# A change to a kernel

A Trainium2 kernel in raw Bass. Each change is traced through the code before it is run; then its result is given, and at the end why.

## The inputs

The reference program's inputs, by name, type and shape:

~~~text
x: float32 [16, 256, 128]
ctx_768: float32 [16, 64, 96]
mask_1x1xSxS2_bk0: bool [1, 1, 256, 64]
g_xattn: float32 [4]
g_ffn: float32 [4]
L0_xattn_Wq: float32 [128, 512]
L0_xattn_Wk: float32 [96, 512]
L0_xattn_Wv: float32 [96, 512]
L0_xattn_Wo: float32 [512, 128]
L0_xattn_bo: float32 [128]
L0_ffn_gate_w: float32 [8, 128]
L0_ffn_down_w: float32 [8, 64, 128]
L0_ffn_down_b: float32 [8, 64]
L0_ffn_up_w: float32 [8, 128, 64]
L0_ffn_up_b: float32 [8, 128]
L1_xattn_wq: float32 [128, 128]
L1_xattn_bq: float32 [128]
L1_xattn_wk: float32 [96, 128]
L1_xattn_bk: float32 [128]
L1_xattn_wv: float32 [96, 128]
L1_xattn_bv: float32 [128]
L1_xattn_wo: float32 [128, 128]
L1_xattn_bo: float32 [128]
L1_ffn_router_w: float32 [128, 8]
L1_ffn_router_b: float32 [8]
L1_ffn_we_gate: float32 [8, 128, 128]
L1_ffn_we_up: float32 [8, 128, 128]
L1_ffn_we_down: float32 [8, 128, 128]
L2_xattn_Wq: float32 [128, 1024]
L2_xattn_Wk: float32 [96, 1024]
L2_xattn_Wv: float32 [96, 1024]
L2_xattn_Wo: float32 [1024, 128]
L2_xattn_bo: float32 [128]
L2_ffn_gate_w: float32 [8, 128]
L2_ffn_gate_bias: float32 [8]
L2_ffn_w1: float32 [8, 128, 128]
L2_ffn_w3: float32 [8, 128, 128]
L2_ffn_w2: float32 [8, 128, 128]
L2_ffn_sw1: float32 [256, 128]
L2_ffn_sw3: float32 [256, 128]
L2_ffn_sw2: float32 [128, 256]
L3_xattn_ln_gamma: float32 [128]
L3_xattn_ln_beta: float32 [128]
L3_xattn_Wq: float32 [128, 1024]
L3_xattn_Wkv: float32 [96, 2048]
L3_xattn_Wo: float32 [1024, 128]
L3_xattn_bo: float32 [128]
L3_ffn_clip_x: float32 [1]
L3_ffn_clip_down: float32 [1]
L3_ffn_w_gate: float32 [352, 128]
L3_ffn_w_up: float32 [352, 128]
L3_ffn_w_down: float32 [128, 352]
~~~

## The kernel

This version passes the check below. Parts that the changes do not touch are left out, as marked.

~~~python
from collections import namedtuple
from contextlib import ExitStack
import concourse.bass as bass
from concourse import mybir
F32 = mybir.dt.float32
BF16 = mybir.dt.bfloat16
F32R = mybir.dt.float32r
U8 = mybir.dt.uint8
I32 = mybir.dt.int32
ALU = mybir.AluOpType
ACT = mybir.ActivationFunctionType
AX = mybir.AxisListType
ds = bass.ds
P = 128
BATCHES = 16
SEQ = 256
# ... lines 17 to 19 left out
TILES = BATCHES * SEQ // P
BANK = 512
GROUPS = TILES // 4
# ... lines 23 to 30 left out
class Layer:
    def __init__(self, l, H, dh, K, before):
# ... lines 33 to 35 left out
        self.tile0 = TILES * l
        self.half0 = TILES * sum(b.halves for b in before)
# ... lines 38 to 42 left out
ATTN = []
for _l, (_heads, _dh, _rows) in enumerate([(8, 64, DC), (16, 8, DC + 1), (16, 64, DC), (16, 64, DC)]):
    ATTN.append(Layer(_l, _heads, _dh, _rows, ATTN[:]))
FIRST, LAST = -5, 36
NORM_STEPS = TILES + 5
DRAIN = range(TILES - 2, TILES + 3)
# ... lines 49 to 54 stand in the diff
SLOT = 2 * P
CAP = SPARSE * P + SLOT
SLOTS = 2 * SPARSE * P // SLOT + EXPERTS - 1
# ... lines 58 to 67 left out
SORTED = EXPERTS * CAP + (EXPERTS - 1) * SLOT
# ... lines 69 to 80 left out
DENSE = {l: dense_steps(l) for l in (1, 2)}
def part(l, last):
    return [d for d in DENSE[l] if (d.g == GROUPS - 1 and (l == 2 or d.e >= 4)) == last]
# ... lines 84 to 87 left out
def tile(l, n):
    return n if l < 2 else (n + SPARSE * (l - 1)) % TILES
# ... lines 90 to 93 left out
class Signals:
    def __init__(self, sem):
# ... lines 96 to 144 left out
        self.turned_evac = sem("turned_evac")
# ... lines 146 to 173 left out
        self.router_evac = sem("router_evac")
# ... lines 175 to 200 left out
        self.route_step = sem("route_step")
        self.x_split = sem("x_split")
        self.w_split = sem("w_split")
        self.gu_done = sem("gu_done")
# ... lines 205 to 207 left out
        self.acc_done = sem("acc_done")
# ... lines 209 to 233 left out
def opening(step):
    for t in OPENING:
        step(t, t % 4, t // 4)
def beside(step, t, between):
    step(t, t % 4, t // 4, between)
def steps(eng, step):
    for t in range(OPENING[-1] + 1, 4):
        step(t, t % 4, t // 4)
    with eng.Fori(1, 6) as i:
        for r in range(4):
# ... lines 244 to 252 stand in the diff
    k, u = (t - 12) // RG, (t - 12) % RG
    return k if u == RANK_PHASE[l] and 0 <= k < 3 else None
# ... lines 255 to 267 left out
def flamingo_program(nc, io):
    with ExitStack() as ctx:
# ... lines 270 to 275 left out
        S = [ps("S0", [P, 1024]), ps("S1", [P, 1024])]
        PT = ps("PT", [P, 1024])
        GV = ps("GV", [P, BANK])
        OX = ps("OX", [P, BANK])
        halves = lambda t: (t[:, 0:BANK], t[:, BANK:2 * BANK])
        m_banks = [halves(PT), halves(S[0])]
        n_banks = [(GV[:, :], OX[:, :]), halves(S[1])]
        x = sb("x", [P, TILES, D])
        xnT_wide = sb("xnT", [P, SPARSE + TILES * P])
# ... lines 285 to 300 left out
        ident_bf = sb("ident_bf", [P, P], BF16)
        ones = sb("ones", [P, P])
# ... lines 303 to 355 left out
        lg = sb("lg", [P, TILES, 8])
        ra = sb("ra", [P, TILES, 8])
        rb = sb("rb", [P, TILES, 8])
        oh1 = sb("oh1", [P, TILES, 8])
        oh2 = sb("oh2", [P, TILES, 8])
        m1 = sb("m1", [P, TILES])
        m2 = sb("m2", [P, TILES])
        r1 = sb("r1", [P, TILES])
        r2 = sb("r2", [P, TILES])
        xn2T = ra[:, :, :].rearrange("p t e -> p (t e)").rearrange("p (n t) -> p n t", n=2)
        gate = sb("gate", [P, RG, 8])
        tri = sb("tri", [P, P], BF16)
        ones_bf = sb("ones_bf", [P, P], BF16)
        base_row = sb("base_row", [1, RG, 8])
        slot_row = sb("slot_row", [8, 32])
        picked_bf = sb("picked_bf", [P, RG, 8], BF16)
        seen = sb("seen", [P, 4, 8], BF16)
        w_second = sb("w_second", [P, 3, RG])
        slots_of = sb("slots_of", [8, 3, 32])
        slots_bf = sb("slots_bf", [8, 32], BF16)
        slot_f = sb("slot_f", [1, 4, 32])
# ... lines 377 to 397 left out
        ys = arena[:, 7168:8192].rearrange("p (n q d) -> p n q d", n=Y_RING, q=2)
        x_sorted = nc.dram_tensor("x_sorted", (SORTED, ROW), F32, kind="Internal").ap()
# ... lines 400 to 405 stand in the diff
        q_max = sb("q_max", [P, 8])
        q_inv = sb("q_inv", [P, 8])
# ... lines 408 to 431 left out
        k0 = {1: 0, 2: len(DENSE[1])}
# ... lines 433 to 440 left out
        def _(sp):
# ... lines 442 to 466 left out
            attention_weights(ATTN[0])
# ... lines 468 to 494 left out
            attention_weights(ATTN[1])
# ... lines 496 to 502 left out
            attention_weights(ATTN[2])
# ... lines 504 to 542 left out
        def _(pool):
            pool.memset(ident[:, :], 0.0).then_inc(s.consts_made, 1)
            pool.memset(ones[:, :], 1.0).then_inc(s.consts_made, 1)
# ... lines 546 to 559 left out
            pool.tensor_copy(ident_bf[:, :], ident[:, :]).then_inc(s.consts2, 1)
# ... lines 561 to 564 left out
            def rank_constants():
                pool.memset(ones_bf[:, :], 1.0).then_inc(s.rank_consts, 1)
                pool.memset(row_d[:, :], 1.0).then_inc(s.rank_consts, 1)
                pool.memset(seen[:, :, :], 0.0).then_inc(s.rank_consts, 1)
                pool.iota(base_row[:, :, :], pattern=[[0, RG], [CAP, 8]], base=0, channel_multiplier=0,
                          allow_small_or_imprecise_dtypes=True).then_inc(s.rank_consts, 1)
                pool.iota(slot_row[:, :], pattern=[[1, 32]], base=0, channel_multiplier=0,
# ... lines 572 to 576 left out
                pool.tensor_copy(tri[:, :], row_d[:, :]).then_inc(s.rank_consts, 1)
            def scatter(l, k, v, which=(0, 1)):
                a = ATTN[l]
                if v == 0 and 0 in which:
                    if l == 1 and k == 0:
                        pool.wait_ge(s.filled, 2 * FILLS * 16)
                    done(pool, s.slot_y, SLOTS * (l - 1) - 1)
                    pool.wait_ge(s.xn2_done, a.tile0 + RG * k + RG)
                    pool.wait_ge(s.route_step, PICK0[l] + PICK_OPS[l] * k + TAILED[l])
                    pool.wait_ge(s.pos_step, POS_OPS * (3 * (l - 1) + k + 1))
                if v == 4 and 0 in which:
                    pool.wait_ge(s.scattered1, 16 * (SPARSE * (l - 1) + RG * k + RG))
                    pool.tensor_copy(token_rows[l][:, RG * k:RG * k + RG, D:ROW], w_second[:, k, :].unsqueeze(2)).then_inc(s.second_tail, 1)
                    pool.wait_ge(s.second_tail, 3 * (l - 1) + k + 1)
                pick, sm = v // 4, (s.scattered1, s.scattered2)[v // 4]
                for n in (RG * k + 2 * (v % 4) + w for w in which):
                    pool.indirect_dma_start(x_sorted, bass.IndirectOffsetOnAxis(ap=pos[l][:, pick, n:n + 1], axis=0),
                                            token_rows[l][:, n, :], None).then_inc(sm, 16)
# ... lines 595 to 604 left out
            def attention(a):
                def deviations(t, r):
                    first, second = is_tile(t + 4), is_tile(t - 1)
                    if first:
# ... lines 609 to 611 left out
                    if not first and not second:
                        return
                    kinds = slice(0 if first else 1, 2 if second else 1)
# ... lines 615 to 618 left out
                    else:
                        if first:
# ... lines 621 to 623 left out
                        pool.wait_ge(s.rstd_step, NORM_STEPS * 3 + min(t + 5, TILES) + max(t, 0))
                    pool.tensor_tensor(inverse[:, r, kinds, 1], inverse[:, r, kinds, 0], neg_half[:, :].to_broadcast(wide), ALU.pow).then_inc(s.rstd_done, 1)
                def step(t, r, i, between=None):
# ... lines 627 to 638 left out
                    if a.l in (1, 2) and t >= SCATTER_FROM[a.l]:
                        scatter(a.l, (t - SCATTER_FROM[a.l]) // 8, (t - SCATTER_FROM[a.l]) % 8, (0,))
# ... lines 641 to 656 left out
                    if chunks and 0 <= t + 2 < chunks:
# ... lines 658 to 660 left out
                        if a.l == 2:
                            pool.wait_ge(s.gu_done, k0[2])
# ... lines 663 to 668 left out
                            gather_second(a.l - 1, t + 2)
                    if a.l == 1 and t in (32, 35):
# ... lines 671 to 679 stand in the diff
            def split(high, low, src, sm, n):
                pool.tensor_copy(high, src).then_inc(sm, 1)
                pool.wait_ge(sm, n + 1)
                pool.tensor_tensor(low, src, high.bitcast(F32), ALU.subtract).then_inc(sm, 1)
            def split_tokens(l, g):
                par = g % 2
                pool.wait_ge(s.xT2_evac, TILES * l + 4 * g + 4)
                split(xh[:, par, :], xl[:, par, :], xnT[:, g * BANK:g * BANK + BANK], s.x_split, splits_before(l, g) - 2)
# ... lines 688 to 710 left out
            step = attention(ATTN[0])
            opening(step)
            steps(pool, step)
            pool.wait_ge(s.g_done, ATTN[1].gfill0)
            pool.wait_ge(s.attn_w_loaded, W_LOADS[1])
            pool.tensor_copy(wq1, wq_in[:, 0:P]).then_inc(s.wq1_copied, 1)
            pool.wait_ge(s.out_done, TILES)
# ... lines 718 to 728 left out
            pool.wait_ge(s.m_evac, ATTN[2].mn0)
            step = attention(ATTN[1])
            opening(step)
            straight(step)
            for v in range(8):
                pool.wait_ge(s.gu_done, v + 1)
                scatter(1, 2, v)
            slots(1)
            step = attention(ATTN[2])
# ... lines 738 to 748 stand in the diff
            step = attention(ATTN[3])
            opening(step)
            straight(step)
# ... lines 752 to 767 left out
        def _(act):
# ... lines 769 to 776 left out
            def prep(a, between=None):
                K = a.K
                if between:
                    between()
# ... lines 781 to 812 left out
            def attention(a):
                routed, rt0 = a.l in (1, 2), TILES * (a.l - 1)
                def step(t, r, i, between=None):
# ... lines 816 to 828 left out
                    if is_tile(n):
# ... lines 830 to 834 left out
                        if a.l == 3:
                            act.activation(dst, OX[:, 0:P], ACT.Identity, scale=ln_g[:, :], bias=ln_b[:, :]).then_inc(s.xT_evac, 1)
                        else:
                            act.activation(dst, OX[:, 0:P], ACT.Copy).then_inc(s.xT_evac, 1)
                    n = t - 3
                    if is_tile(n):
                        done(act, s.xT2_done, a.tile0 + n)
                        dst = xn2T[:, (r + 1) % 2, :] if a.l == 1 and n < SPARSE else xnT[:, ds(n * P, P)]
                        act.activation(dst, OX[:, P:2 * P], ACT.Copy, accum_out=token_sum[:, ds(n, 1)] if a.l == 0 else None).then_inc(s.xT2_evac, 1)
                    if routed and is_tile(t - 4):
                        done(act, s.router_done, rt0 + t - 4)
                        act.activation(lg[:, ds(t - 4, 1), :].rearrange("p a e -> p (a e)"), OX[:, 3 * P:3 * P + 8],
                                       ACT.Copy).then_inc(s.router_evac, 1)
                    if routed and ranked(a.l, t) is not None:
# ... lines 849 to 851 left out
                        act.activation(rk.rearrange("p t e -> p (t e)"), OX[:, 3 * P + 8:3 * P + 72], ACT.Copy).then_inc(s.rank_evac, 1)
# ... lines 853 to 885 left out
                    if is_tile(n):
                        for k in range(a.halves):
                            done(act, s.turned, a.half0 + a.halves * n + k)
                            if not a.small:
                                done(act, s.out_done, a.tile0 + n - 2)
                            act.activation(pT[:, r % 2, BANK * k:BANK * k + BANK], PT[:, BANK * k:BANK * k + BANK],
                                           ACT.Copy).then_inc(s.turned_evac, 1)
# ... lines 893 to 896 left out
                    if between:
                        between()
# ... lines 899 to 906 left out
            prep(ATTN[0], gates)
            step = attention(ATTN[0])
# ... lines 909 to 915 left out
            act.activation(w0T[:, :, :].rearrange("p a b -> p (a b)"), PT[0:8, 0:3 * BATCHES], ACT.Copy).then_inc(s.f0_T_evac, 1)
            act.wait_ge(s.f0_cols, 1)
            act.activation(w0col[:, :, :].rearrange("p a b -> p (a b)"), PT[:, BANK:BANK + 2 * BATCHES], ACT.Copy).then_inc(s.f0_cols_evac, 1)
            act.activation(table[:, :], eps[:, :], ACT.Gelu).then_inc(s.table_warm, 1)
            step1 = attention(ATTN[1])
# ... lines 921 to 931 left out
            def fold_evac(a, n):
# ... lines 933 to 936 left out
                for e in range(2):
# ... lines 938 to 944 stand in the diff
                    act.activation(silu[:, d.k % 2, :], S[0][:, BANK * (d.k % 2):BANK * (d.k % 2) + BANK], ACT.Silu).then_inc(s.silu_done, 1)
                def high(j):
                    J = SLOTS * (l - 1) + j
# ... lines 948 to 955 stand in the diff
                high(0)
                high(1)
                for j in range(SLOTS):
                    J = SLOTS * (l - 1) + j
                    act.wait_ge(s.slot_gu, J + 1)
                    done(act, s.slot_hid, J - 2)
                    act.activation(slot_silu[:, j % 2, :], slot_bank(j)[:, 0:SLOT], ACT.Silu).then_inc(s.slot_silu, 1)
                    if j + 2 < SLOTS:
                        high(j + 2)
                last = part(l, True)
                one(last[0])
                for n, d in enumerate(last):
                    def next_one():
                        if n + 1 < len(last):
                            one(last[n + 1])
                    if d.e in OPENING_EXPERT[l]:
                        beside(step, OPENING_EXPERT[l][d.e], next_one)
                    else:
                        next_one()
# ... lines 975 to 983 stand in the diff
                act.activation(wq3[:, q, :, :].rearrange("p c n -> p (c n)"), S[q % 2][:, 0:384], ACT.Copy).then_inc(s.q_evac, 1)
# ... lines 985 to 997 left out
            def silu_of(g, c):
                done(act, s.gu3_done, 3 * g + c)
                done(act, s.h3_done, 3 * (g - 1) + c)
                src = S[0][:, BANK * c:BANK * c + BANK] if c < 2 else PT[:, 0:BANK]
# ... lines 1002 to 1034 left out
        def _(dve):
# ... lines 1036 to 1048 left out
            def attention(a):
# ... lines 1050 to 1056 left out
                def step(t, r, i, between=None):
# ... lines 1058 to 1081 left out
                    if is_tile(t - 1):
# ... lines 1083 to 1087 left out
                        elif a.l == 3:
                            dve.scalar_tensor_tensor(out=xt, in0=OX[:, 2 * P:3 * P], scalar=mask_row[:, (r + 1) % 2:(r + 1) % 2 + 1], in1=xt,
                                                     op0=ALU.add, op1=ALU.add).then_inc(s.x_done, 1)
                        else:
                            dve.tensor_tensor(xt, OX[:, 2 * P:3 * P], xt, ALU.add).then_inc(s.x_done, 1)
# ... lines 1093 to 1174 left out
            def after():
                dve.wait_ge(s.route_step, route_count[0])
# ... lines 1177 to 1254 left out
            def routing1(k, at):
                L = lg[:, RG * k:RG * k + RG, :]
                if at == (0, 0):
                    dve.wait_ge(s.router_evac, RG * k + RG)
# ... lines 1259 to 1313 left out
            def routing2(k, at):
                L = lg[:, RG * k:RG * k + RG, :]
                if at == (0, 0):
                    done(dve, s.route_exp, 4 + k - 1)
                    dve.wait_ge(s.router_evac, TILES + RG * k + RG)
# ... lines 1319 to 1406 left out
            prep(ATTN[0])
            step = attention(ATTN[0])
# ... lines 1409 to 1411 left out
            dve.tensor_scalar(bq_scaled[:, :], bq_in[:, :], ATTN[1].scale, None, ALU.mult).then_inc(s.bq_made, 1)
# ... lines 1413 to 1420 left out
            dve.wait_ge(s.xT2_evac, TILES)
# ... lines 1422 to 1425 left out
            one, two, rv = oh1[0:16, 0, :], oh2[0:16, 0, :], rev[0:16, :]
            first, second, total, e2 = (v[0:16, 0:1] for v in (m1, m2, r1, r2))
            W12, T12 = lg[0:16, 3, 0:2], lg[0:16, 3, 2:4]
            route(dve.tensor_reduce(first, OX[0:16, 0:8], AX.X, ALU.max))
            route(dve.tensor_scalar(E0, OX[0:16, 0:8], first, 1.0 / SEQ, ALU.subtract, ALU.mult))
# ... lines 1431 to 1433 left out
            route(dve.tensor_scalar(one, A0, T12[:, 0:1], None, ALU.is_equal))
            route(dve.scalar_tensor_tensor(out=B0, in0=one, scalar=-BIG, in1=E0, op0=ALU.mult, op1=ALU.add))
# ... lines 1436 to 1444 left out
            route(dve.reciprocal(first, total))
            route(dve.tensor_scalar(W12[:, 0:1], first, tg[0:16, 4:5], None, ALU.mult))
            route(dve.tensor_tensor(W12[:, 1:2], W12[:, 0:1], e2, ALU.mult))
            route(dve.tensor_scalar(Z0, one, W12[:, 0:1], None, ALU.mult))
# ... lines 1449 to 1466 left out
            def add0(b):
                done(dve, s.down0_done, b)
                xb = x[:, 2 * b:2 * b + 2, :].rearrange("p t d -> p (t d)")
                dve.tensor_tensor(xb, PT[:, BANK * (b % 2):BANK * (b % 2) + SEQ], xb, ALU.add).then_inc(s.x0_done, 1)
            for b in range(3):
                up_weights(b)
            step1 = attention(ATTN[1])
# ... lines 1474 to 1484 left out
            straight(step1)
            q = link(dve, s.q_step, [0])
            def weight_scales(e):
# ... lines 1488 to 1500 left out
                if e == 6:
                    q(dve.tensor_scalar(sig[:, :], sig[:, :], 1.0, None, ALU.add))
# ... lines 1503 to 1520 stand in the diff
                slots_count(dve.tensor_scalar(slot_start[:, :], slot_f[:, 3, :], float(SLOT), None, ALU.mult))
                slots_count(dve.tensor_scalar(slot_expert[:, :], slot_f[:, 0, :], float(EXPERTS - 1), None, ALU.min))
                slots_stage[0] += 3
            slots_stage = [0]
            def last_routing1(product):
                L = lg[:, 24:32, :]
                dve.wait_ge(s.router_evac, TILES)
                dve.wait_ge(s.route_exp, 3)
                add_router_bias(L)
# ... lines 1530 to 1536 stand in the diff
                mark(dve.tensor_tensor(pick_a, one8, b8(w8[:, 0, :]), ALU.mult))
                after()
                mark(dve.tensor_tensor(pick_b, two8, b8(w8[:, 1, :]), ALU.mult))
                after()
                mark(dve.tensor_tensor(gate[:, :, :], pick_a, pick_b, ALU.add))
            def last_routing2():
# ... lines 1543 to 1545 left out
                dve.wait_ge(s.router_evac, 2 * TILES)
                dve.wait_ge(s.route_exp, 7)
                after()
                mark(dve.tensor_reduce(max8, L, AX.X, ALU.max))
                after()
                mark(dve.tensor_tensor(less8, L, b8(max8), ALU.subtract))
            def last_gates2(stage):
                if stage == 0:
                    dve.wait_ge(s.route_exp, 8)
                    after()
                    mark(dve.tensor_reduce(s1, exp8, AX.X, ALU.add))
                    after()
                    mark(dve.reciprocal(r8, s1))
                    after()
                    mark(dve.tensor_tensor(key_sc, exp8, b8(r8), ALU.mult))
                    after()
                    mark(dve.tensor_tensor(key8, key_sc, gbias[:, :].unsqueeze(1).to_broadcast([P, RG, 8]), ALU.add))
                elif stage == 1:
                    for i in range(4):
                        top_two(i, key8)
                elif stage == 2:
                    for i in range(4, 8):
                        top_two(i, key8)
                elif stage == 3:
                    for i in range(8, 11):
                        top_two(i, key8)
                elif stage == 4:
                    after()
                    mark(dve.tensor_tensor(pick_b, one8, two8, ALU.add))
                    after()
# ... lines 1576 to 1582 stand in the diff
                    b = d.k % 2
                    dve.tensor_tensor(hid[:, b, :], S[1][:, BANK * b:BANK * b + BANK], silu[:, b, :], ALU.mult).then_inc(s.hid_done, 1)
                def gather(d):
                    if not d.closes:
                        return
                    done(dve, s.down_done, d.k)
                    done(dve, s.acc_done, d.a - 1)
                    for q in range(4):
                        n = 4 * d.g + q
                        scalar = tg[:, 6:7] if d.e == 9 else gate[:, n - SPARSE, d.e:d.e + 1]
                        xt = x[:, tile(l, n), :]
                        ins = dve.scalar_tensor_tensor(out=xt, in0=PT[:, BANK * d.half + P * q:BANK * d.half + P * q + P],
                                                       scalar=scalar, in1=xt, op0=ALU.mult, op1=ALU.add)
                    ins.then_inc(s.acc_done, 1)
# ... lines 1597 to 1600 left out
                def slot_product(j):
# ... lines 1602 to 1604 left out
                    dve.tensor_tensor(slot_hid[:, j % 2, :], slot_bank(j)[:, SLOT:2 * SLOT], slot_silu[:, j % 2, :], ALU.mult).then_inc(s.slot_hid, 1)
                def slot_gated(j):
                    J = SLOTS * (l - 1) + j
                    dve.wait_ge(s.slot_down, J + 1)
                    if J >= Y_RING:
                        dve.wait_ge(s.y_stored[J % Y_RING], 16 * (J // Y_RING))
# ... lines 1611 to 1631 stand in the diff
                low(0)
                low(1)
# ... lines 1634 to 1642 left out
                last = part(l, True)
                product(last[0])
                for n, d in enumerate(last):
                    def product_gather():
                        if n + 1 < len(last):
                            product(last[n + 1])
                        gather(d)
                    if d.e in OPENING_EXPERT[l]:
                        beside(step, OPENING_EXPERT[l][d.e], product_gather)
                    else:
                        product_gather()
# ... lines 1654 to 1662 stand in the diff
            dve.wait_ge(s.amax_x_done, TILES)
            dve.tensor_reduce(amax1[:, 0:1], amax_x[:, :], AX.X, ALU.max).then_inc(s.amax_done, 1)
# ... lines 1665 to 1673 left out
            def product(g, c):
                done(dve, s.silu3_done, 3 * g + c)
                src = S[1][:, BANK * c:BANK * c + BANK] if c < 2 else PT[:, BANK:2 * BANK]
                dve.scalar_tensor_tensor(out=hid3[:, c, ds(g * BANK, BANK)], in0=src, scalar=gscale[:, 3 + c:4 + c],
                                         in1=silu3[:, c, :], op0=ALU.mult, op1=ALU.mult).then_inc(s.h3_done, 1)
# ... lines 1679 to 1683 left out
            for c in range(3):
                product(0, c)
            with dve.Fori(1, GROUPS) as g:
                product(g, 0)
                maximum(g - 1)
                product(g, 1)
                product(g, 2)
# ... lines 1691 to 1707 left out
            def scale_y(g):
# ... lines 1709 to 1711 left out
                dve.tensor_tensor(y[:, r, :, :], PT[:, BANK * r:BANK * r + BANK].rearrange("p (t d) -> p t d", d=D),
# ... lines 1713 to 1722 left out
        def _(pe):
            def mm(out, lhsT, rhs, start=True, stop=True):
                return pe.matmul(out, lhsT, rhs, start=start, stop=stop)
            def keep_busy(count, bank):
                for _ in range(count):
                    mm(bank[:, 0:P], ones[:, :], ones[:, :])
            pe.wait_ge(s.consts_made, 2)
            keep_busy(WARM_UP, OX)
# ... lines 1731 to 1736 left out
            keep_busy(WARM_WEIGHTS, OX)
# ... lines 1738 to 1757 left out
            def fold(a, n):
                q, K = n // 2, a.K
                if n == 0:
                    pe.wait_ge(s.attn_w_loaded, W_LOADS[a.l])
                    pe.wait_ge(s.router_evac, TILES * (a.l - 1))
# ... lines 1763 to 1773 left out
            def rank(l, k):
# ... lines 1775 to 1782 left out
                mm(out, ones[0:1, :], base_row[:, :, :], start=False).then_inc(s.rank_done, 1)
# ... lines 1784 to 1788 left out
            def attention(a):
                H, K = a.H, a.K
                routed, rt0 = a.l in (1, 2), TILES * (a.l - 1)
                def step(t, r, i, between=None):
# ... lines 1793 to 1824 left out
                    elif is_tile(t + 3) or is_tile(t - 3) or (routed and is_tile(t - 4)):
                        if isinstance(t, int):
                            done(pe, s.x_done, a.tile0 + min(t - 1, TILES - 1))
                            if not is_tile(t - 1):
                                done(pe, s.xT_evac, a.tile0 + min(t + 2, TILES - 1))
                                done(pe, s.xT2_evac, a.tile0 + max(min(t - 4, TILES - 1), -1))
                                if routed:
                                    done(pe, s.router_evac, rt0 + max(t - 5, -1))
# ... lines 1833 to 1836 left out
                    if routed and is_tile(t - 4):
# ... lines 1838 to 1841 left out
                        mm(OX[:, 3 * P:3 * P + 8], left, router_w[:, :] if a.l == 1 else gwT[:, 1, :]).then_inc(s.router_done, 1)
                    if routed and ranked(a.l, t) is not None:
                        rank(a.l, ranked(a.l, t))
                    if is_tile(t + 3):
                        pe.wait_ge(s.xn_done, a.tile0 + t + 4)
                        pe.transpose(OX[:, 0:P], xn[:, (r + 3) % 2, :], ident[:, :]).then_inc(s.xT_done, 1)
                    if is_tile(t - 3):
                        pe.wait_ge(s.xn2_done, a.tile0 + t - 2)
                        src = token_rows[a.l][:, t - 3, 0:D] if routed and t - 3 < SPARSE else xn2[:, (r + 1) % 2, :]
                        pe.transpose(OX[:, P:2 * P], src, ident[:, :]).then_inc(s.xT2_done, 1)
                    def output1():
                        out = GV[:, 0:P]
                        pe.wait_ge(s.attn_evac, t)
                        mm(out, ones[0:1, :], bo_in[0:1, 1, :], stop=False)
# ... lines 1856 to 1864 left out
                    def heads1():
                        pe.wait_ge(s.v_evac, a.fill0 + 2 * (2 * i + r // 2) + 2)
                        done(pe, s.x_done, a.tile0 + t - 1)
                        for c in range(8):
                            if c % 4 == 0:
                                done(pe, s.turned_evac, a.half0 + 2 * t + c // 4)
# ... lines 1871 to 1912 left out
                    def turn(k):
                        pe.wait_ge(s.probs_done, a.tile0 + t + 1)
                        done(pe, s.turned_evac, a.half0 + a.halves * (t - 1) + k)
                        for c in range(4):
                            o = BANK * k + P * c
                            ins = pe.transpose(PT[:, o:o + P], probs[:, r, o:o + P], ident[:, :])
                        ins.then_inc(s.turned, 1)
                    def output():
# ... lines 1921 to 1926 left out
                        if routed and is_tile(t - 4):
                            pe.wait_ge(s.router_evac, rt0 + t - 3)
                        if routed and ranked(a.l, t) is not None:
                            pe.wait_ge(s.rank_evac, 3 * (a.l - 1) + ranked(a.l, t) + 1)
                        for c in range(a.C):
                            if c % 4 == 0:
                                done(pe, s.turned_evac, a.half0 + a.halves * t + c // 4)
                            ins = mm(OX[:, 2 * P:3 * P], pT[:, r % 2, P * c:P * c + P], V[:, (r // 2) % 2, P * c:P * c + P],
                                     start=(c == 0), stop=(c == a.C - 1))
                        ins.then_inc(s.out_done, 1)
                    if isinstance(t, int) and t in DRAIN:
# ... lines 1938 to 1944 stand in the diff
                    if is_tile(t) and a.halves == 2:
# ... lines 1946 to 1954 left out
                    if between:
                        between()
# ... lines 1957 to 1965 left out
            prep(ATTN[0])
            pe.wait_ge(s.add_row_made, 2)
            step = attention(ATTN[0])
# ... lines 1969 to 1971 left out
            pe.wait_ge(s.xT2_evac, TILES)
            pe.wait_ge(s.f0_loaded, F0)
            pe.wait_ge(s.small_loaded, SMALL)
            pe.wait_ge(s.n_evac, ATTN[2].mn0)
            keep_busy(WARM_POOLED, S[1])
            pe.wait_ge(s.route_step, ROUTE["pooled"])
            mm(OX[0:16, 0:8], pooled[:, :], gwT[:, 0, :]).then_inc(s.f0_logits, 1)
# ... lines 1979 to 1984 left out
            for n, v in enumerate((oh1[0:16, 0, :], oh2[0:16, 0, :], lg[0:16, 2, :])):
                ins = pe.transpose(PT[0:8, 16 * n:16 * n + 16], v, ident[0:16, 0:16])
            ins.then_inc(s.f0_gates_T, 1)
            pe.wait_ge(s.f0_T_evac, 1)
            for k in range(2):
                rows = slice(BN * k, BN * k + BN)
                mm(PT[rows, BANK:BANK + 16], ones[0:16, 0:BN], ra[0:16, 2 * k:2 * k + 2, :].rearrange("p a e -> p (a e)"))
                ins = mm(PT[rows, BANK + 16:BANK + 32], db_in[:, :], w0T[:, k, :])
            ins.then_inc(s.f0_cols, 1)
            pe.wait_ge(s.f0_idx, 1)
            pe.wait_ge(s.m_evac, ATTN[2].mn0)
# ... lines 1996 to 2001 left out
            def down0(b):
# ... lines 2003 to 2006 left out
                mm(PT[:, o:o + SEQ].rearrange("p (q d) -> p q d", q=2), w0T[:, 2, b:b + 1].to_broadcast([8, P]),
                   upb_in[:, :].unsqueeze(1).to_broadcast([8, 2, D]), stop=False)
                for q in range(2):
                    ins = mm(PT[:, o + P * q:o + P * q + P], h0[:, b % 4, P * q:P * q + P], wu_sel[:, b, :], start=False, stop=q == 1)
                ins.then_inc(s.down0_done, 1)
            pe.wait_ge(s.wq1_copied, 1)
            step1 = attention(ATTN[1])
            for b in range(3):
                up0(b)
            for b in range(BATCHES):
# ... lines 2017 to 2022 left out
                else:
# ... lines 2024 to 2044 stand in the diff
                    pe.wait_ge(s.x_split, splits_before(l, d.g))
                    high, low = xh[:, par, :], xl[:, par, :]
                    for n, sm in enumerate((s.silu_done, s.hid_done)):
                        done(pe, sm, d.k - 2)
                        cols = slice(P * (E * n + d.e), P * (E * n + d.e) + P)
                        o = S[n][:, BANK * b:BANK * b + BANK]
                        mm(o, w_low[:, cols], high, stop=False)
                        mm(o, w_high[:, cols], low, start=False, stop=False)
                        ins = mm(o, w_high[:, cols], high, start=False)
                    ins.then_inc(s.gu_done, 1)
                def down(d):
                    done(pe, s.acc_done, d.a - 2)
                    if not d.closes:
                        zero = seen[0:1, 0, 0:1]
                        mm(PT[:, BANK * d.half:BANK * d.half + BANK], zero.to_broadcast([1, P]), zero.to_broadcast([1, BANK]), stop=False)
                    done(pe, s.hid_done, d.k)
                    single = d.opens and d.closes
                    for q in range(4):
                        o = BANK * d.half + P * q
                        ins = mm(PT[:, o:o + P], hid[:, d.k % 2, P * q:P * q + P], down_w[:, P * d.e:P * d.e + P],
                                 start=single, stop=single or d.closes and q == 3)
                    ins.then_inc(s.down_done, 1)
# ... lines 2067 to 2073 left out
                def slot_gate_up(j):
# ... lines 2075 to 2079 left out
                    for n in range(2):
                        o = slot_bank(j)[:, SLOT * n:SLOT * n + SLOT]
# ... lines 2082 to 2086 left out
                def slot_out(j):
# ... lines 2088 to 2095 left out
                    for q in range(2):
                        o = BANK * (j % 2) + P * q
                        ins = mm(PT[:, o:o + P], slot_hid[:, j % 2, P * q:P * q + P], right)
# ... lines 2099 to 2115 stand in the diff
                        pe.wait_ge(s.n_evac, ATTN[l + 1].mn0 + 2)
                        turn_rows(0)
                        turn_rows(1)
                    down(d)
                slot_gate_up(0)
                for j in range(SLOTS):
# ... lines 2122 to 2125 left out
                    else:
                        gate_up(part(l, True)[0])
                    if j == 0:
                        pe.wait_ge(s.acc_done, first[-1].a + 1)
# ... lines 2130 to 2132 left out
                last = part(l, True)
                for n, d in enumerate(last):
                    def next_gate_up():
                        if n + 1 < len(last):
                            gate_up(last[n + 1])
# ... lines 2138 to 2141 left out
                    down(d)
            straight(step1)
            step2 = attention(ATTN[2])
# ... lines 2145 to 2153 stand in the diff
            pe.wait_ge(s.q_step, Q3["weights"])
            pe.wait_ge(s.q_round, 27)
# ... lines 2156 to 2161 left out
            mm(GV[:, 0:D], ones[:, :], row_d[:, :]).then_inc(s.q3_rs, 1)
            pe.wait_ge(s.q_evac, 4)
            def gate_up3(g):
                done(pe, s.xq_made, g)
                rhs = xq[:, ds(g, 1), :].rearrange("p a t -> p (a t)")
                for c in range(3):
                    done(pe, s.silu3_done, 3 * (g - 1) + c)
                    mm(S[0][:, BANK * c:BANK * c + BANK] if c < 2 else PT[:, 0:BANK], wq3[:, 0, c, :], rhs)
                    done(pe, s.h3_done, 3 * (g - 1) + c)
                    mm(S[1][:, BANK * c:BANK * c + BANK] if c < 2 else PT[:, BANK:2 * BANK], wq3[:, 1, c, :], rhs).then_inc(s.gu3_done, 1)
# ... lines 2172 to 2174 left out
            def down3(g, r):
# ... lines 2176 to 2178 left out
                for q in range(4):
                    for c in range(3):
                        ins = mm(PT[:, BANK * r + P * q:BANK * r + P * q + P], hq[:, r, c, P * q:P * q + P], wq3[:, 2, c, :],
# ... lines 2182 to 2244 left out
~~~

## The check

Each version is built for the chip and then run in the instruction-level simulator with its race detector on. The run must end, and the outputs must be finite and agree with the reference within bounds. A version can fail by a data race, a semaphore race, a deadlock, NaN or inf, wrong values, a read of memory that it has not written, or a refusal by the build. The simulator fills memory that was never written with NaN and refuses most reads of bytes that still belong to an earlier tile.

## Change 1, to the kernel above

~~~diff
--- before.py
+++ after.py
@@ -49,6 +49,8 @@
 OPENING = (-5, -4, -3)
 OPENING_EXPERT = {1: {4: -5, 5: -4, 6: -3}, 2: {4: -5, 6: -4, 8: -3}}
 FOLD_EXPERT = {0: 0, 2: 1, 4: 2, 6: 3}
+EARLY = {31: (0,), 32: (1, 2), 33: (3, 4), 34: (5, 6), 35: (7,)}
+EARLY_UNITS = 8
 BIAS_EXPERT = 3
 SPARSE = 24
 RG = 8
@@ -244,9 +246,12 @@
             step(4 * i + r, r, i)
     for t in range(24, LAST):
         step(t, t % 4, t // 4)
-def straight(step):
-    for t in range(OPENING[-1] + 1, LAST):
+def straight(step, until=LAST):
+    for t in range(OPENING[-1] + 1, until):
         step(t, t % 4, t // 4)
+def drain_beside(step, units):
+    for t in EARLY:
+        step(t, t % 4, t // 4, lambda: units(EARLY[t]))
 def is_tile(n):
     return not isinstance(n, int) or 0 <= n < TILES
 def ranked(l, t):
@@ -400,6 +405,8 @@
         y_sorted = nc.dram_tensor("y_sorted", (SORTED, D), F32, kind="Internal").ap()
         def slot_bank(j):
             return (S[0][:, 0:BANK], S[1][:, 0:BANK], S[0][:, BANK:2 * BANK], S[1][:, BANK:2 * BANK])[j % 4]
+        def counts_bank(l):
+            return PT[:, BANK:2 * BANK] if l == 1 else OX
         def turn_bank(j):
             return (GV, OX)[j % 2][:, 0:SLOT]
         q_in = sb("q_in", [P, 3, 3, P])
@@ -671,9 +678,12 @@
                         split_tokens(1, 6 + t // 35)
                     if a.l in (1, 2) and t >= SCATTER_FROM[a.l]:
                         scatter(a.l, (t - SCATTER_FROM[a.l]) // 8, (t - SCATTER_FROM[a.l]) % 8, (1,))
+                    if a.l == 2 and 28 <= t < 30:
+                        pool.wait_ge(s.gu_done, k0[2])
+                        split_tokens(2, t - 28)
                     if a.l == 2 and 32 <= t < 34:
-                        pool.wait_ge(s.gu_done, k0[2])
-                        split_tokens(2, t - 32)
+                        pool.wait_ge(s.gu_done, k0[2] + 2 * (t - 31))
+                        split_tokens(2, t - 30)
                     if a.l == 3 and 19 <= t < 28:
                         round_weights(t - 19)
                 return step
@@ -738,11 +748,12 @@
             opening(step)
             straight(step)
             pending = [(1, v) for v in range(LAST - SCATTER_FROM[2] - 8, 8)] + [(2, v) for v in range(8)]
-            for g in range(2, 8):
+            for g in range(4, 8):
                 pool.wait_ge(s.gu_done, k0[2] + 2 * (g - 1))
                 split_tokens(2, g)
                 if g < 6:
-                    scatter(2, *pending[g - 2])
+                    scatter(2, *pending[2 * g - 8])
+                    scatter(2, *pending[2 * g - 7])
             for k, v in pending[4:]:
                 scatter(2, k, v)
             slots(2)
@@ -938,7 +949,7 @@
                     ins = act.activation(by_parity[:, e, :, :], (GV, OX)[e][0:DC, :].rearrange("p (c d) -> p c d", d=D),
                                          ACT.Copy if out is M else ACT.Identity, scale=scale)
                 ins.then_inc(sm, 1)
-            def moe(l, step):
+            def moe(l, step, drained=None):
                 def one(d):
                     done(act, s.gu_done, d.k)
                     done(act, s.hid_done, d.k - 2)
@@ -948,8 +959,11 @@
                     act.wait_ge(s.rowsT_done, J + 1)
                     done(act, s.slot_gu, J - 2)
                     act.activation(xs_high[:, j % 2, :], turn_bank(j), ACT.Copy).then_inc(s.rows_high, 1)
+                first = part(l, False)
+                if drained:
+                    drain_beside(drained, lambda ns: [one(first[n]) for n in ns])
                 last_route_exponential(l)
-                for d in part(l, False):
+                for d in first[EARLY_UNITS if drained else 0:]:
                     one(d)
                     if d.g == 6 and d.e in FOLD_EXPERT:
                         fold_evac(ATTN[l + 1], FOLD_EXPERT[d.e])
@@ -975,9 +989,9 @@
             straight(step1)
             step2 = attention(ATTN[2])
             moe(1, step2)
-            straight(step2)
+            straight(step2, min(EARLY))
             step3 = attention(ATTN[3])
-            moe(2, step3)
+            moe(2, step3, step2)
             straight(step3)
             for q in range(3):
                 act.wait_ge(s.q_done, q + 1)
@@ -1503,18 +1517,18 @@
                     q(dve.reciprocal(sig[:, :], sig[:, :]))
                     q(dve.tensor_scalar(sig[:, :], sig[:, :], 1.0 / QMAX, None, ALU.mult))
             slots_count = link(dve, s.slots_step, [0])
-            def count_slots():
+            def count_slots(l):
                 done(dve, s.slots_done, slots_stage[0])
-                slots_count(dve.tensor_scalar(slots_of[:, 0, :], PT[0:8, BANK:BANK + 32], 0.5 * SLOT - 0.5, 1.0 / SLOT, ALU.add, ALU.mult))
+                slots_count(dve.tensor_scalar(slots_of[:, 0, :], counts_bank(l)[0:8, 0:32], 0.5 * SLOT - 0.5, 1.0 / SLOT, ALU.add, ALU.mult))
                 slots_count(dve.tensor_scalar(slots_of[:, 0, :], slots_of[:, 0, :], MAGIC, -MAGIC, ALU.add, ALU.add))
                 slots_count(dve.tensor_copy(slots_bf[:, :], slots_of[:, 0, :]))
-            def slots_before():
+            def slots_before(l):
                 done(dve, s.slots_done, slots_stage[0] + 1)
-                slots_count(dve.tensor_tensor(slots_of[:, 1, :], PT[0:8, BANK + 32:BANK + 64], slot_row[:, :], ALU.is_le))
+                slots_count(dve.tensor_tensor(slots_of[:, 1, :], counts_bank(l)[0:8, 32:64], slot_row[:, :], ALU.is_le))
                 slots_count(dve.tensor_tensor(slots_of[:, 2, :], slots_of[:, 1, :], slots_of[:, 0, :], ALU.mult))
-            def slot_table():
+            def slot_table(l):
                 done(dve, s.slots_done, slots_stage[0] + 2)
-                slots_count(dve.tensor_copy(slot_f[:, 0:2, :], PT[0:1, BANK + 64:BANK + 128].rearrange("p (a n) -> p a n", a=2)))
+                slots_count(dve.tensor_copy(slot_f[:, 0:2, :], counts_bank(l)[0:1, 64:128].rearrange("p (a n) -> p a n", a=2)))
                 slots_count(dve.scalar_tensor_tensor(out=slot_f[:, 2, :], in0=slot_f[:, 0, :], scalar=float(CAP // SLOT), in1=slot_f[:, 1, :],
                                                      op0=ALU.mult, op1=ALU.subtract))
                 slots_count(dve.tensor_tensor(slot_f[:, 3, :], slot_f[:, 2, :], slot_row[0:1, :], ALU.add))
@@ -1530,7 +1544,7 @@
                 for i in range(11):
                     top_two(i, L)
                 gap()
-                slots_before()
+                slots_before(1)
                 dve.wait_ge(s.route_exp, 4)
                 pair_weights(1, w8[:, 0, :], w8[:, 1, :])
                 after()
@@ -1576,7 +1590,7 @@
                     mark(dve.tensor_tensor(pick_a, pick_b, key_sc, ALU.mult))
                     after()
                     mark(dve.tensor_scalar(gate[:, :, :], pick_a, tg[:, 6:7], None, ALU.mult))
-            def moe(l, step):
+            def moe(l, step, drained=None):
                 def product(d):
                     done(dve, s.silu_done, d.k)
                     done(dve, s.down_done, d.k - 2)
@@ -1611,21 +1625,33 @@
                     dve.tensor_tensor(ys[:, J % Y_RING, :, :], PT[:, BANK * (j % 2):BANK * (j % 2) + SLOT].rearrange("p (q d) -> p q d", q=2),
                                       xs[:, J % X_RING, :, D:ROW].to_broadcast([P, 2, D]), ALU.mult).then_inc(s.slot_y, 1)
                 first = part(l, False)
-                count_slots()
+                start = 0
+                def early(ns):
+                    for n in ns:
+                        product(first[n])
+                        if n:
+                            gather(first[n - 1])
+                if drained:
+                    drain_beside(drained, early)
+                    start = EARLY_UNITS - 1
+                count_slots(l)
                 if l == 1:
                     last_routing1(None)
                 else:
                     last_routing2()
-                    slots_before()
-                product(first[0])
+                    slots_before(2)
+                if not drained:
+                    product(first[0])
                 for n, d in enumerate(first):
+                    if n < start:
+                        continue
                     if n + 1 < len(first):
                         product(first[n + 1])
                     gather(d)
-                    if n == 0:
-                        slot_table()
-                    if l == 2 and n in (1, 3, 5, 7, 9):
-                        last_gates2((n - 1) // 2)
+                    if n == start:
+                        slot_table(l)
+                    if l == 2 and start < n <= start + 5:
+                        last_gates2(n - start - 1)
                     if d.g == 6 and d.e == BIAS_EXPERT:
                         dve.wait_ge(s.v_done, ATTN[l].fill0 + BATCHES * ATTN[l].halves)
                         prep(ATTN[l + 1])
@@ -1654,9 +1680,9 @@
                 dve.wait_ge(s.acc_done, last[-1].a + 1)
             step2 = attention(ATTN[2])
             moe(1, step2)
-            straight(step2)
+            straight(step2, min(EARLY))
             step3 = attention(ATTN[3])
-            moe(2, step3)
+            moe(2, step3, step2)
             straight(step3)
             q3 = link(dve, s.q3_step, [0])
             dve.wait_ge(s.xT2_evac, 4 * TILES)
@@ -1938,7 +1964,7 @@
                         pe.wait_ge(s.sub_done, a.tile0 + TILES - 1)
                         if a.l == 0 and t == 31:
                             keys1()
-                        else:
+                        elif not between:
                             keep_busy(WARM_DRAIN, S[0][:, 0:P] if a.l else S[1][:, 0:P])
                     if is_tile(t):
                         turn(0)
@@ -2024,21 +2050,22 @@
                     batch()
             pe.wait_ge(s.x0_done, BATCHES)
             slot_down = [pe.alloc_register(f"slot_down{n}") for n in range(4)]
-            def moe(l, step):
+            def moe(l, step, drained=None):
                 E = ffn_tiles[l]
+                counts = counts_bank(l)
                 down_w = down_weights[l]
                 slots0 = SLOTS * (l - 1)
                 def count_slots(stage):
                     if stage == 0:
                         pe.wait_ge(s.route_step, PICK0[l] + PICK_OPS[l] * 2 + (16 if l == 1 else 20))
-                        ins = mm(PT[0:8, BANK:BANK + 32], seen[:, 3, :], ones_bf[:, 0:32])
+                        ins = mm(counts[0:8, 0:32], seen[:, 3, :], ones_bf[:, 0:32])
                     elif stage == 1:
                         pe.wait_ge(s.slots_step, 10 * (l - 1) + 3)
-                        mm(PT[0:8, BANK + 32:BANK + 64], tri[0:8, 0:8], slots_bf[:, :], stop=False)
-                        ins = mm(PT[0:8, BANK + 32:BANK + 64], ident_bf[0:8, 0:8], slots_bf[:, :], start=False)
+                        mm(counts[0:8, 32:64], tri[0:8, 0:8], slots_bf[:, :], stop=False)
+                        ins = mm(counts[0:8, 32:64], ident_bf[0:8, 0:8], slots_bf[:, :], start=False)
                     else:
                         pe.wait_ge(s.slots_step, 10 * (l - 1) + 5)
-                        ins = mm(PT[0:1, BANK + 64:BANK + 128].rearrange("p (a n) -> p a n", a=2), ones[0:8, 0:1], slots_of[:, 1:3, :])
+                        ins = mm(counts[0:1, 64:128].rearrange("p (a n) -> p a n", a=2), ones[0:8, 0:1], slots_of[:, 1:3, :])
                     ins.then_inc(s.slots_done, 1)
                 def gate_up(d):
                     par, b = d.g % 2, d.k % 2
@@ -2099,17 +2126,34 @@
                     ins.then_inc(s.slot_down, 1)
                 pe.wait_ge(s.w_split, 16 if l == 1 else 36)
                 first = part(l, False)
+                start = 0
+                def early(ns):
+                    for n in ns:
+                        gate_up(first[n])
+                        if n == 1:
+                            pe.wait_ge(s.turned_evac, ATTN[l + 1].half0)
+                        if n:
+                            down(first[n - 1])
+                if drained:
+                    drain_beside(drained, early)
+                    start = EARLY_UNITS - 1
+                    pe.wait_ge(s.router_evac, 2 * TILES)
                 count_slots(0)
-                gate_up(first[0])
-                count_slots(1)
+                if not drained:
+                    gate_up(first[0])
+                    count_slots(1)
                 for n, d in enumerate(first):
+                    if n < start:
+                        continue
                     if n + 1 < len(first):
                         gate_up(first[n + 1])
-                    if n == 0:
+                    if n == start and drained:
+                        count_slots(1)
+                    if n == start + (1 if drained else 0):
                         count_slots(2)
                     if d.g == 6 and d.e in FOLD_EXPERT:
                         fold(ATTN[l + 1], FOLD_EXPERT[d.e])
-                    if n == 1:
+                    if n == start + (2 if drained else 1):
                         pe.wait_ge(s.slots_step, 10 * l)
                     if n + 1 == len(first):
                         pe.wait_ge(s.m_evac, ATTN[l + 1].mn0 + 2)
@@ -2145,9 +2189,9 @@
             moe(1, step2)
             pe.wait_ge(s.hid_done, k0[2])
             pe.wait_ge(s.add_row_made, 4)
-            straight(step2)
+            straight(step2, min(EARLY))
             step3 = attention(ATTN[3])
-            moe(2, step3)
+            moe(2, step3, step2)
             pe.wait_ge(s.hid_done, k_end)
             pe.wait_ge(s.add_row_made, 6)
             straight(step3)
~~~

### Trace

1. Hunks in order.
- `EARLY`/`EARLY_UNITS`: eight units spread over steps 31..35.
- `straight(step, until)` and `drain_beside`: schedule helpers.
- `counts_bank(l)`: PT bank 1 for layer 1, OX for layer 2.
- Pool step: token splits of layer 2, groups 0..1 at t=28, 29 and groups 2..3 at t=32, 33 (`xh`, `xl`, `x_split`, `gu_done`).
- Pool tail: groups 4..7, two scatters each for groups 4 and 5.
- ACT `moe`: units 0..7 beside step2's drain (S[0], `silu`).
- DVE `count_slots`, `slots_before`, `slot_table`: bank parameter.
- DVE `moe`: early products and gathers; `start = 7`; `slot_table` and `last_gates2` move.
- PE step: no `keep_busy` when `between` is given.
- PE `moe`: early `gate_up`/`down` (S, PT), counts moved.
- Callers: `straight(step2, 31)`, `moe(2, step3, step2)`.

2. Helpers. `straight` stops at 30 and `drain_beside` runs 31, 32, 33, 34, 35, so no step is lost. The lambda reads `t` late, but `between()` is called inside that same `step` call, so it sees the current value. Units are 0 | 1,2 | 3,4 | 5,6 | 7, eight in all, each once.

3. S banks. Could `gate_up(first[0])` at t=31 overwrite scores of tile 31? `turn` carries `pe.wait_ge(s.probs_done, a.tile0 + t + 1)` and stands before `between()`. Probs of tile 31 exist by then, so its scores have been consumed. At t=31 `is_tile(t)` holds, so the wait is issued. `keep_busy` into S[0] is skipped from t=31 on, so it does not clobber bank 0. Closed.

4. PT banks. `down(first[0])` runs at n=1, in step 32, after `pe.wait_ge(s.turned_evac, ATTN[l + 1].half0)`, which covers every turned half of layers 0..2. ACT evacuates tile 31 in its own step 31, before it reaches step 32. No cycle, no overwrite.

5. Splits. Old tail: group g waited for `k0[2] + 2 * (g - 1)`. Since group g reuses the parity slot of g-2, that count says each group before 6 has two units; groups 0..5 hold n=0..11. New trips: t=32 splits group 2 after k0+2 (group 0's units 0,1, PE step 32); t=33 splits group 3 after k0+4 (units 2,3, PE step 33). PE needs group 2 for unit 4 in step 33, and Pool's t=32 split waits only for unit 1. Unit 6 in step 34 needs group 3, whose split waits only for unit 3. Tail g=4 waits for k0+6, g=7 for k0+12. The count `x_split` keeps its order 0,1,2,3,4.. . Groups 0 and 1 at t=28, 29 need `xT2_evac` 2*32+4 and +8, long past. Whether `xh` shares bytes with attention buffers is in left-out lines.

6. x tiles. Early gathers touch groups 0..2 (`gather(first[6])` does not close if pairs are 8,9), physical tiles 24..31 and 0..3 under `tile(2, n)`. The drain still works on n=28..31, physical 20..23. Disjoint.

7. OX for the counts. PE waits `router_evac` 64 before `count_slots(0)`. ACT's last router copy follows its earlier xT2 copy in the same queue. DVE reads at `[0:8, 0:32]`, `[0:8, 32:64]`, `[0:1, 64:128]` match the writes. PE's later writers of OX are `fold` at group 6 (n≥12) and `turn_rows`, while `slots_step` 20 is awaited at n=9. Closed.

8. Slot handshake, layer 2. DVE `count_slots` gives steps 11..13; PE at n=7 issues `gate_up(first[8])`, whose waits are silu/hid of unit 6 (done in step 34) and group 4's split. Then `count_slots(1)` waits for 13. DVE `slots_before(2)` makes 15. PE at n=8 does `gate_up(first[9])`, needing hid of unit 7, done early, then `count_slots(2)` waits for 15. DVE at n=7: product(8), gather(7), `slot_table` up to 20. PE at n=9: `gate_up(first[10])` needs hid 8, issued before that table; then the wait for 10*2=20. No cycle.

9. Down/gather counts. DVE product(n) waits down n-2; PE has issued down(n-1) after `gate_up(n)`. At the join, early ends with gather(6), down(6), gate_up(7); the loop resumes with product(8), gather(7) and gate_up(8), down(7). No unit is skipped or doubled. ACT resumes at `first[8:]`, after `last_route_exponential`, whose inputs come from DVE routing; DVE's `last_routing2` waits for `router_evac` and exponent signals, beside DVE's own routing counts.

10. Gates of layer 2. Old: stages at n=1,3,5,7,9, so `gate` was written at n=9. New: `if l == 2 and start < n <= start + 5: last_gates2(n - start - 1)` with start=7 gives n=8→0, 9→1, 10→2, 11→3, 12→4. Stage 4 holds the write `mark(dve.tensor_scalar(gate[:, :, :], pick_a, tg[:, 6:7], ...))`. Does any gather read `gate` at or before n=12? The loop body is `product(first[n + 1])`, `gather(d)`, then the gate stage.

11. What is first[12]? By step 5, units 0..11 belong to groups 0..5, and n=12 opens group 6. `gate` has only eight columns, so unit e=8 cannot be gathered by itself; it must stay open and e=9 close it with `tg[:, 6:7]`. `OPENING_EXPERT[2] = {4: -5, 6: -4, 8: -3}` must meet steps -5, -4, -3 in order, so e=8 follows 4 and 6, and 9 follows 8. `FOLD_EXPERT` likewise runs 0, 2, 4, 6 in order. So first[12] is a routed expert, by all signs e=0, and has its own gate factor, so it closes on its own. `dense_steps` itself is left out; the printed uses fix this much.

12. At n=12, then: product(13); `gather(first[12])` reads `gate[:, n - SPARSE, d.e:d.e + 1]` with n=24..27; only afterwards `last_gates2(4)` writes `gate`. No wait in `gather` concerns routing: `down_done` and `acc_done` only. The bytes still hold layer 1's gates, written by `tensor_tensor(gate[:, :, :], pick_a, pick_b, ALU.add)`. They are initialised and finite, and reader and both writers are on DVE in program order, so no NaN and no cross-engine race follows. Tiles 24..27 of the layer's order receive expert 0 weighted by layer 1's routing: tokens that did not choose it get it, and others lose it or get a wrong weight. From n=13 on the gates are right.

13. Could the stale read be reported as a race first? The later overwrite of `gate` comes after the gather on the same queue, and stage 4's `after()` waits for the increment of the `pick_a` op, issued after that gather; the Trainium skill gives ScalarE/VectorE/GpSimdE queues as strict FIFO, and its same-engine warning concerns reads after writes. The layer 1 write is far earlier and waited for via `after()`. A value fault is what remains.

14. Weighing. Schedule, banks and counts of the early units close. The gate pipeline ends one trip late, on every schedule: 512 tokens get one expert's output with another layer's weight, in residual x, feeding layer 3. Such an error should exceed the bounds. The expected result is finite, wrong outputs.

Verdict before the run: it gives wrong values (chance of passing: 8 in 100).

### Result

The version failed with a data race.

~~~text
RaceCondition: Single-core race (core 0)
READ(gate) without proper synchronization with prior op WRITE(gate) which is DVE instruction #1641, but this READ is only synchronized with DVE instructions through #1640.
Prior Instruction I-11050 : DVE TensorScalarPtr wait:S[route_step]>=197 out=[dt.float32@gate_set:[[64, 128], [1, 64]]] in=[dt.float32@rb_set:[[256, 128], [1, 64]], dt.float32@tg_set+6:[[8, 128], [1, 1]]] op0=AluOpType.mult reverse0=False op1=AluOpType.bypass reverse1=False apply_transpose=False is_tensor_scalar_addr=False is_scalar_tensor_tensor=False is_tensor_tensor_scan=False negate_second_output=False  update:S[route_step]++1
Current Instruction I-11056 : DVE TensorScalarPtr wait:S[acc_done]>=23 out=[dt.float32@x_set+2048:[[4096, 128], [1, 128]]] in=[dt.float32@PT_set+512:[[1024, 128], [1, 128]], dt.float32@gate_set+1:[[64, 128], [1, 1]], dt.float32@x_set+2048:[[4096, 128], [1, 128]]] op0=AluOpType.mult reverse0=False op1=AluOpType.add reverse1=False apply_transpose=False is_tensor_scalar_addr=False is_scalar_tensor_tensor=True is_tensor_tensor_scan=False negate_second_output=False 
~~~

## Trying a fix

The message pairs DVE #1641, stage 4's write of `gate`, with a gather reading `gate_set+1`: n=24, e=1. `x_set+2048` is tile 16, which is `tile(2, 24)`. By step 11's order this is first[13]. `start < n <= start + 5` puts the write at the end of trip 12. The gather in trip 13 waits only for `acc_done` 23, signalled by first[12]'s gather before that write; the write waits for `route_step` 197, and its own increment is awaited by nobody. Formerly the gather of first[11] lay between write and reader. The same line makes first[12] read layer 1's gates, as step 12 found. A repair must issue the write before first[12]'s gather, and a wait or an explicit drain must cover it there. Stages at trips 7 to 11 plus an `after()` supply both; a wait alone leaves first[12] stale.

~~~diff
--- before.py
+++ after.py
@@ -1591,4 +1591,5 @@
                     after()
                     mark(dve.tensor_scalar(gate[:, :, :], pick_a, tg[:, 6:7], None, ALU.mult))
+                    after()
             def moe(l, step, drained=None):
                 def product(d):
@@ -1651,6 +1652,6 @@
                     if n == start:
                         slot_table(l)
-                    if l == 2 and start < n <= start + 5:
-                        last_gates2(n - start - 1)
+                    if l == 2 and start <= n < start + 5:
+                        last_gates2(n - start)
                     if d.g == 6 and d.e == BIAS_EXPERT:
                         dve.wait_ge(s.v_done, ATTN[l].fill0 + BATCHES * ATTN[l].halves)
~~~

Stage 4 now ends trip 11, and `after()` waits for its `route_step` increment, so first[12] and first[13] read layer 2's completed gates. Stage 0 in trip 7 waits for `route_exp` 8, which ACT issues before first[8], and product(8) already needs that unit's silu. No count changes. What remains is a second fault hidden behind the stop, in the later fold, slots or last units, or a dependence in left-out routing lines. Chance of passing: 85 in 100.

The patched version passed the check.

The run confirms schedule and wait together; it tested neither hunk alone, and the patched version was not run on a chip. The patch cures both the stale read and the race, and keeps the early units; the gate stages move one trip earlier, and `product(first[13])` now also stands behind `after()`. "waits only for `acc_done` 23" is false: `gather` also has `done(dve, s.down_done, d.k)`. The printed code places ACT's `last_route_exponential` before first[8]; that it raises `route_exp` to 8 rests on left-out lines.

## Why change 1 failed

The rule is the one of the Trainium skill's VectorE page: DVE program order does not make a same-engine read-after-write safe.

Before the change existing waits carried the order without an explicit one. The write came at n=9, and unit 12's product, issued at n=11, followed it, so the `down_done` wait of unit 12's gather covered it, as did `acc_done` through unit 11's gather. At the failing unit 13 both lead back to instructions before the write: its product is issued ahead of the stage in trip 12, and so is unit 12's gather.

The stages at n=7 to 11 put unit 13's product after the write, but unit 12's stays ahead of it, hence the `after()`.

On a chip the reported pair may be benign, since `product(first[14])` lies between and the page measured that one intervening DVE op removes the staleness. The same late stage also lets unit 12's gather run before `gate` is rewritten, which would give wrong weights on a chip (not run).

The trace in hindsight. Step 12 found the late stage but closed too early with "From n=13 on the gates are right", and it excused the accesses because they are "on DVE in program order". Step 13 considered the overwrite after unit 12's read and cited FIFO order. It named the read-after-write warning but never applied it to the next gather, so its conclusion "A value fault is what remains" is false, and step 14's expected result rests on it.

The printed code sufficed: tracing `down_done` and `acc_done` of unit 13's gather back to the instructions that lead to them shows that neither follows `last_gates2(4)`.

The wrong-value fault of step 12 is likely real, but the race stopped the run, so no result shows it. The patched version does not have it, because stage 4 at n=11 and its `after()` precede `gather(first[12])`.

To carry over. When a staged DVE computation moves to later loop trips, trace the waits of every later reader on the same engine back to the final write or to a DVE compute instruction issued after it. Program order and an old distance in trips do not replace that wait.
